# Deferred wait for the per-tile output store in the guarded per-head fallback path, with a credit semaphore for the row buffer

A Trainium2 kernel in raw Bass, reviewed for correctness before it was run.

## The reference

~~~python
import numpy as np
import jax
import jax.numpy as jnp
def _softmax(x, axis=-1):
    return jax.nn.softmax(x, axis=axis)
def _gelu(x):
    return jax.nn.gelu(x, approximate=True)
def _silu(x):
    return jax.nn.silu(x)
def _sigmoid(x):
    return jax.nn.sigmoid(x)
def _layernorm(x, axis=-1, eps=1e-05):
    m = jnp.mean(x, axis=axis, keepdims=True)
    v = jnp.var(x, axis=axis, keepdims=True)
    return (x - m) / jnp.sqrt(v + eps)
def _scatter_add(tgt, idx, src, axis=0):
    return tgt.at[idx].add(src)
def _segment_sum(src, seg, n):
    return jax.ops.segment_sum(src, seg, n)
kernel_name = 'mk_seq_postln_d1_jaxref_r8_489696'
def setup_inputs(seed: int=0):
    np.random.seed(seed)
    _w = jnp.asarray
    def _L0_attn_setup():
        import jax, jax.numpy as jnp
        import numpy as np
        import math
        D_MODEL = 128
        N_HEADS = 16
        DH = D_MODEL // N_HEADS
        THETA = 10000.0
        def _rope_tables(S):
            inv_freq = 1.0 / THETA ** (jnp.arange(0, DH, 2, dtype=jnp.float32) / DH)
            ang = jnp.arange(S, dtype=jnp.float32)[:, None] * inv_freq[None, :]
            cos = jnp.concatenate([jnp.cos(ang), jnp.cos(ang)], axis=-1)
            sin = jnp.concatenate([jnp.sin(ang), jnp.sin(ang)], axis=-1)
            return (cos, sin)
        def _apply_rope(x, cos, sin):
            x1, x2 = jnp.split(x, 2, axis=-1)
            rot = jnp.concatenate([-x2, x1], axis=-1)
            c = cos[None, :, None, :]
            s = sin[None, :, None, :]
            return x * c + rot * s
        key = jax.random.key(seed)
        k1, k2, k3 = jax.random.split(key, 3)
        x = jax.random.normal(k1, (4, 256, D_MODEL), dtype=jnp.float32)
        qkv = 0.01 * jax.random.normal(k2, (3 * D_MODEL, D_MODEL), dtype=jnp.float32)
        wo = 0.01 * jax.random.normal(k3, (D_MODEL, D_MODEL), dtype=jnp.float32)
        return {'x': x, 'qkv': qkv, 'wo': wo}
    _L0_attn_in = _L0_attn_setup()
    def _L0_ffn_setup():
        import jax, jax.numpy as jnp
        import numpy as np
        DIM = 128
        HIDDEN = 384
        SCALE = 1.0 / 127.0
        def _dequant(w_int, dtype):
            return w_int.astype(dtype) * jnp.asarray(SCALE, dtype)
        key = jax.random.key(seed)
        k_x, k_g, k_u, k_d = jax.random.split(key, 4)
        x = jax.random.normal(k_x, (4, 256, DIM), dtype=jnp.float32)
        w_gate = jax.random.randint(k_g, (HIDDEN, DIM), -127, 128, dtype=jnp.int32)
        w_up = jax.random.randint(k_u, (HIDDEN, DIM), -127, 128, dtype=jnp.int32)
        w_down = jax.random.randint(k_d, (DIM, HIDDEN), -127, 128, dtype=jnp.int32)
        return {'x': x, 'w_gate': w_gate, 'w_up': w_up, 'w_down': w_down}
    _L0_ffn_in = _L0_ffn_setup()
    _d = {'L0_attn_x': _L0_attn_in['x'], 'L0_attn_qkv': _L0_attn_in['qkv'], 'L0_attn_wo': _L0_attn_in['wo'], 'L0_ffn_w_gate': _L0_ffn_in['w_gate'], 'L0_ffn_w_up': _L0_ffn_in['w_up'], 'L0_ffn_w_down': _L0_ffn_in['w_down']}
    _x0 = _d['L0_attn_x']
    _d['L0_attn_x'] = jax.random.normal(jax.random.fold_in(jax.random.key(seed), 1), (2, 1024, 128), dtype=_x0.dtype)
    del _x0
    return _d
def reference(L0_attn_x, L0_attn_qkv, L0_attn_wo, L0_ffn_w_gate, L0_ffn_w_up, L0_ffn_w_down):
    def _L0_attn_ref(x, qkv, wo):
        import jax, jax.numpy as jnp
        import numpy as np
        import math
        D_MODEL = 128
        N_HEADS = 16
        DH = D_MODEL // N_HEADS
        THETA = 10000.0
        def _rope_tables(S):
            inv_freq = 1.0 / THETA ** (jnp.arange(0, DH, 2, dtype=jnp.float32) / DH)
            ang = jnp.arange(S, dtype=jnp.float32)[:, None] * inv_freq[None, :]
            cos = jnp.concatenate([jnp.cos(ang), jnp.cos(ang)], axis=-1)
            sin = jnp.concatenate([jnp.sin(ang), jnp.sin(ang)], axis=-1)
            return (cos, sin)
        def _apply_rope(x, cos, sin):
            x1, x2 = jnp.split(x, 2, axis=-1)
            rot = jnp.concatenate([-x2, x1], axis=-1)
            c = cos[None, :, None, :]
            s = sin[None, :, None, :]
            return x * c + rot * s
        B, S, D = x.shape
        QKV = x @ qkv.T
        Q, K, V = jnp.split(QKV, 3, axis=-1)
        q = Q.reshape(B, S, N_HEADS, DH)
        k = K.reshape(B, S, N_HEADS, DH)
        v = V.reshape(B, S, N_HEADS, DH)
        cos, sin = _rope_tables(S)
        q = _apply_rope(q, cos, sin)
        k = _apply_rope(k, cos, sin)
        q = q.transpose(0, 2, 1, 3)
        k = k.transpose(0, 2, 1, 3)
        v = v.transpose(0, 2, 1, 3)
        scores = jnp.einsum('bhsd,bhtd->bhst', q, k) / math.sqrt(float(DH))
        mask = jnp.tril(jnp.ones((S, S), dtype=scores.dtype))
        scores = scores * mask
        scores = jnp.where(scores == 0.0, -jnp.inf, scores)
        attn = jax.nn.softmax(scores, axis=-1)
        out = jnp.einsum('bhst,bhtd->bhsd', attn, v)
        out = out.transpose(0, 2, 1, 3).reshape(B, S, D)
        return out @ wo.T
    def _L0_ffn_ref(x, w_gate, w_up, w_down):
        import jax, jax.numpy as jnp
        import numpy as np
        DIM = 128
        HIDDEN = 384
        SCALE = 1.0 / 127.0
        def _dequant(w_int, dtype):
            return w_int.astype(dtype) * jnp.asarray(SCALE, dtype)
        wg = _dequant(w_gate, x.dtype)
        wu = _dequant(w_up, x.dtype)
        wd = _dequant(w_down, x.dtype)
        gate = jnp.einsum('bsd,hd->bsh', x, wg)
        up = jnp.einsum('bsd,hd->bsh', x, wu)
        h = jax.nn.silu(gate) * up
        return jnp.einsum('bsh,dh->bsd', h, wd)
    x = L0_attn_x
    x = _layernorm(x + _L0_attn_ref(x, L0_attn_qkv, L0_attn_wo), axis=-1)
    x = _layernorm(x + _L0_ffn_ref(x, L0_ffn_w_gate, L0_ffn_w_up, L0_ffn_w_down), axis=-1)
    return x
_drawn_inputs = setup_inputs
def setup_inputs(seed=0):
    import zlib
    import numpy as np
    out = dict(_drawn_inputs(seed))
    spreads = {}
    factors = {'L0_attn_qkv': 8.0, 'L0_attn_wo': 8.0}
    for name, (base, spread) in spreads.items():
        noise = np.random.default_rng([zlib.crc32(name.encode()), seed]).standard_normal(out[name].shape)
        drawn = base * np.exp(spread * noise) if base else spread * noise
        out[name] = jnp.asarray(drawn.astype(out[name].dtype))
    for name, factor in factors.items():
        out[name] = (out[name] * factor).astype(out[name].dtype)
    return out
~~~

## The kernel before

This version passed the check below.

Parts that the change does not touch are left out, as marked.

~~~python
from contextlib import ExitStack
import concourse.bass as bass
from concourse import mybir
F32 = mybir.dt.float32
BF16 = mybir.dt.bfloat16
I32 = mybir.dt.int32
ALU = mybir.AluOpType
ACT = mybir.ActivationFunctionType
AX_X, AX_XYZ = mybir.AxisListType.X, mybir.AxisListType.XYZ
P = 128
B, S, D = 2, 1024, 128
HEADS, DH = 16, 8
HID = 384
NHC = HID // P
C = 512
CT = C // P
HALVES = S // C
NCH = B * HALVES
NT = S // P
SCORE_SCALE = float(DH) ** -0.5
DEQUANT = 1.0 / 127.0
EPS = 1e-5
WINDOW, V_LIMIT = 2.0, 1e12
RING = 3
NP = 8
LAG = 4
SETS, GROUPS = 2, 2
SH = HEADS // SETS
TERMS = 9
ROWS = TERMS * DH
# ... lines 31 to 100 left out
def build(nc, x, qkv, wo, w_gate, w_up, w_down, cos_t, sin_t, out, stacks):
# ... lines 102 to 121 left out
    with ExitStack() as ctx:
        def sb(name, shape, dt=F32):
            return ctx.enter_context(nc.sbuf_tensor(name, shape, dt))
        def sem(name):
            return ctx.enter_context(nc.semaphore(name))
        slots = [ctx.enter_context(nc.psum_tensor(f"slot{i}", [P, 2, C], F32)) for i in range(RING)]
        o_acc = ctx.enter_context(nc.psum_tensor("o_acc", [P, C], F32))
        side = ctx.enter_context(nc.psum_tensor("side", [P, C], F32))
        ident = sb("ident", [P, P])
        x_sb = sb("x_sb", [P, B * NT, P])
        xT = sb("xT", [P, 2, C])
        w_qkv = sb("w_qkv", [P, 3, P])
# ... lines 134 to 146 left out
        ks = sb("ks", [ROWS, SETS, HALVES, SH, C], BF16)
        vs = sb("vs", [P, B * NT, SETS * 4, GROUPS, 32])
        p_sb = sb("p_sb", [P, NP, 2, C])
        o_sb = sb("o_sb", [P, SETS, C])
# ... lines 151 to 200 left out
        tile_rstd = sem("tile_rstd")
        tile_written = sem("tile_written")
        stack_written = [sem(f"stack_written{c}") for c in range(NCH)]
        stacks_loaded = [sem(f"stacks_loaded{k}") for k in range(len(blocks))]
# ... lines 205 to 225 left out
        masked, keep, probs, probsT, low = wide[0], wide[1], wide[2], wide[3], wide[6]
        causal = p_sb[:, 4:6].rearrange("p n a c -> p (n a c)")
        v_head = wide[7][:, 0:NT * DH].rearrange("p (t d) -> p t d", d=DH)
        attn_rows, attnT = wide[7][:, P:2 * P], wide[7][:, 2 * P:3 * P]
        top, shift, den, inv = (wide[7][:, 3 * P + i:3 * P + i + 1] for i in range(4))
        row, row_T = y[:, 0, 0], y[:, 0, 1]
        row_eg, row_h = gu[:, 0, 0, 0:HID], gu[:, 0, 1, 0:HID]
        def flag_of(eng):
            eng.wait_ge(dve_emptied, number(by_dve, ("flag", None)))
            return eng.value_load(flag[0:1, 0:1], min_val=0, max_val=1)
        def careful(eng, head_work, tile_work):
            with eng.Fori(0, B) as b:
                with eng.Fori(0, HALVES) as half:
                    with eng.Fori(0, CT) as t:
                        tiles = b * NT + half * CT + t
                        with eng.Fori(0, HEADS // 2) as pair:
                            with eng.Fori(0, 2) as g:
                                head_work(b, half, t, pair, g, tiles * HEADS + pair * 2 + g)
                        if tile_work is not None:
                            tile_work(tiles)
        def last_product(k):
            return number(slotted, [i for i in scores if i[1:4] == blocks[k]][-1])
        def wait_product(eng, it):
            eng.wait_ge(product_ready, number(slotted, it))
        def wait_emptied(eng, it):
            if it[0] == "score":
                eng.wait_ge(zeros_masked, number(scores, it))
            elif it in by_act:
                eng.wait_ge(act_emptied, number(by_act, it))
            else:
                eng.wait_ge(dve_emptied, number(by_dve, it))
        chunk_rows = x.rearrange("b (c t p) d -> (b c) p t d", c=HALVES, p=P)
        out_rows = out.rearrange("b (c t p) d -> (b c) p t d", c=HALVES, p=P)
        def key_halves(k):
            b, half, st = blocks[k]
            had = {h for bb, h, ss in blocks[:k] if (bb, ss) == (b, st)}
            return [h for h in range(half + 1) if not had or h > max(had)]
        @block.sync
        def _(sp):
            sp.dma_start(w_qkv[:], qkv.rearrange("(t p) d -> p t d", p=P)).then_inc(w_qkv_loaded, 16)
            sp.dma_start(cos_sb[:], cos_t).then_inc(rope_loaded, 16)
            sp.dma_start(sin_sb[:], sin_t).then_inc(rope_loaded, 16)
            sp.dma_start(x_sb[:, CT:2 * CT, :], chunk_rows[1]).then_inc(x_loaded[1], 16)
            sp.dma_start(w_o[:], wo).then_inc(w_o_loaded, 16)
            for c in range(2, NCH):
                sp.dma_start(x_sb[:, c * CT:(c + 1) * CT, :], chunk_rows[c]).then_inc(x_loaded[c], 16)
            for n, w in enumerate((w_gate, w_up)):
                sp.dma_start(w_ffn_i[:, n, :].rearrange("p (t d) -> p t d", t=NHC),
                             w.rearrange("(t p) d -> p t d", p=P)).then_inc(w_ffn_loaded, 16)
            sp.dma_start(w_ffn_i[:, 2, :], w_down).then_inc(w_ffn_loaded, 16)
            for it in plan:
                if it[0] in ("q", "k") and it[1] == 0 or it[0] == "rotate" and it[3] == 7:
                    c = it[1]
                    n = it[2] if it[0] == "rotate" else "qk".index(it[0])
                    for part in range(3):
                        sp.wait_ge(part_ready, 3 * (2 * c + n) + part + 1)
                        sp.dma_start(stacks[c, n, part], parts[:, n, part]).then_inc(stack_written[c], 16)
                if it[0] == "load":
                    k = it[1]
                    b, half, st = blocks[k]
                    if k >= 2:
                        sp.wait_ge(product_ready, last_product(k - 2))
                    mine = slice(st * SH * C, (st + 1) * SH * C)
                    for h in key_halves(k):
                        c = b * HALVES + h
                        sp.wait_ge(stack_written[c], 6 * 16)
                        src = stacks[c, 1].rearrange("t (d h) s -> (t d) (h s)", d=DH)[:, mine]
                        sp.dma_start(ks[:, st, h].rearrange("p h s -> p (h s)"),
                                     src.unsqueeze(0).to_broadcast([3, 3 * DH, SH * C])).then_inc(stacks_loaded[k], 16)
                    c = b * HALVES + half
                    for part in range(3):
                        src = stacks[c, 0, part].rearrange("(d h) s -> d (h s)", d=DH)[:, mine]
                        sp.dma_start(qs[3 * DH * part:3 * DH * (part + 1), k % 2].rearrange("p h s -> p (h s)"),
                                     src.unsqueeze(0).to_broadcast([3, DH, SH * C])).then_inc(stacks_loaded[k], 16)
                if it[0] == "scale" and it[2] == 1:
                    e = finishing.index(it[1])
                    sp.wait_ge(rows_normalised, 2 * e + 2)
                    sp.dma_start(out_rows[it[1]], y[:, e % 2]).then_inc(out_written[e % 2], 16)
            ok = flag_of(sp)
            for i in range(2):
                sp.wait_ge(out_written[i], 16 * NCH // 2)
            def fetch(b, half, t, pair, g, n):
                sp.wait_ge(head_done, n + 1)
                rows_of = lambda c, i: stacks[c, i].rearrange("t (d h) s -> t d h s", d=DH)
                for h in range(HALVES):
                    src = stacks[bass.ds(b * HALVES + h, 1), 1].rearrange("o t (d h) s -> h (o t d) s", d=DH)
                    src = src[bass.ds(pair * 2 + g, 1)].to_broadcast([3, 3 * DH, C])
                    sp.dma_start(ks[:, 0, 0, h], src).then_inc(stacks_fetched, 16)
                for part in range(3):
                    src = stacks[bass.ds(b * HALVES + half, 1), 0, part].rearrange("o (d h) s -> h (o d) s", d=DH)
                    src = src[bass.ds(pair * 2 + g, 1), :, bass.ds(t * P, P)].to_broadcast([3, DH, P])
                    sp.dma_start(qs[3 * DH * part:3 * DH * (part + 1), 0, 0, 0:P], src).then_inc(stacks_fetched, 16)
            def send(tiles):
                sp.wait_ge(tile_rows, 5 * tiles + 5)
                sp.dma_start(out.rearrange("b s d -> (b s) d")[bass.ds(tiles * P, P)], row).then_inc(tile_written, 16)
                sp.wait_ge(tile_written, 16 * tiles + 16)
            with sp.If(ok == 0):
                careful(sp, fetch, send)
        def rotate_step(eng, nce, link, c, n, src, step):
            cs = slice(c % HALVES * C, (c % HALVES + 1) * C)
            if step == 0:
                if n == 1 or c:
                    eng.wait_ge(part_ready, 3 * (2 * c + n))
                link(nce.tensor_tensor(rot[:, 0], src[:], cos_sb[:, cs], ALU.mult))
            elif step in (1, 2):
                lo, hi = ((0, 64), (64, 0))[step - 1]
                link(nce.tensor_tensor(rot[lo:lo + 64, 1], src[hi:hi + 64], sin_sb[hi:hi + 64, cs], ALU.mult))
            elif step == 3:
                link(nce.tensor_tensor(qk[:, n], rot[:, 0], rot[:, 1], ALU.add))
            elif step == 4:
                if c > 0:
                    eng.wait_ge(stack_written[c - 1], 6 * 16)
                nce.tensor_copy(parts[:, n, 0], qk[:, n]).then_inc(part_ready, 1)
            elif step == 5:
                eng.wait_ge(part_ready, 3 * (2 * c + n) + 1)
                link(nce.tensor_tensor(rot[:, 0], qk[:, n], parts[:, n, 0], ALU.subtract))
            elif step == 6:
                nce.tensor_copy(parts[:, n, 1], rot[:, 0]).then_inc(part_ready, 1)
            else:
                eng.wait_ge(part_ready, 3 * (2 * c + n) + 2)
                nce.tensor_tensor(parts[:, n, 2], rot[:, 0], parts[:, n, 1], ALU.subtract).then_inc(part_ready, 1)
        @block.gpsimd
        def _(pool):
            chain = [0]
            def link(ins):
                chain[0] += 1
                ins.then_inc(pool_chain, 1)
                pool.wait_ge(pool_chain, chain[0])
            link(nc.gpsimd.memset(ident[:], 0.0))
            nc.gpsimd.affine_select(out=ident[:], in_=ident[:], compare_op=ALU.not_equal, fill=1.0, base=0,
                                    pattern=[[-1, P]], channel_multiplier=1).then_inc(ident_ready, 1)
            link(nc.gpsimd.memset(vs[:, 0:CT], 0.0))
            for g in range(GROUPS):
                last = nc.gpsimd.memset(vs[:, 0:CT, :, g, 16 + 8 * g:24 + 8 * g], 1.0)
            last.then_inc(vs_preset, 1)
            link(nc.gpsimd.memset(vs[:, CT:B * NT], 0.0))
            for g in range(GROUPS):
                last = nc.gpsimd.memset(vs[:, CT:B * NT, :, g, 16 + 8 * g:24 + 8 * g], 1.0)
            last.then_inc(vs_preset, 1)
            link(nc.gpsimd.memset(minus_half[:], -0.5))
            pool.wait_ge(w_ffn_loaded, 48)
            nc.gpsimd.tensor_scalar(w_ffn, w_ffn_i[:], DEQUANT, None, ALU.mult).then_inc(ffn_dequantised, 1)
            done = {"masks": 0, "rstd": 0, "hidden": 0}
            for it in plan:
                kind = it[0]
                if kind == "rotate":
                    _, c, n, step = it
                    if step == 0:
                        pool.wait_ge(act_emptied, number(by_act, ("qk"[n], c)))
                    if step in (1, 2):
                        pool.wait_ge(causal_masked, done["masks"])
                        if done["rstd"]:
                            pool.wait_ge(rstd_ready, done["rstd"])
                        if done["hidden"]:
                            pool.wait_ge(hidden_ready, done["hidden"])
                    rotate_step(pool, nc.gpsimd, link, c, n, raw[:, n], step)
                elif kind == "score" and it in diagonal:
                    u = scores.index(it)
                    blk = p_sb[:, u % NP].rearrange("p a c -> p (a c)")
                    diag = units[it[2]][it[5]][1]
                    views = {"first": [blk.rearrange("p (a c) -> p a c", a=2)[:, :, 0:P]],
                             "outer": [blk.rearrange("p (a c) -> p a c", a=2)[:, :, lo:lo + P] for lo in (0, 3 * P)],
                             "inner": [blk.rearrange("p (a c) -> p a c", a=4)[:, :, 0:P]]}[diag]
                    pool.wait_ge(zeros_masked, u + 1)
                    for view in views:
                        last = nc.gpsimd.affine_select(out=view, in_=view, compare_op=ALU.is_ge, fill=0.0, base=0,
                                                       pattern=[[0, view.shape[1]], [1, P]], channel_multiplier=-1)
                    last.then_inc(causal_masked, 1)
                    done["masks"] += 1
                elif kind == "stats":
                    n = 2 * finishing.index(it[1]) + it[2]
                    pool.wait_ge(stats_ready, n + 1)
                    nc.gpsimd.tensor_tensor(rstd[:], ve[:], minus_half[:], ALU.pow).then_inc(rstd_ready, 1)
                    done["rstd"] += 1
                elif kind == "gate" and it[1] != tail:
                    m = (3 * finishing.index(it[1]) + it[2]) % 2
                    pool.wait_ge(act_emptied, number(by_act, it))
                    link(nc.gpsimd.tensor_scalar(eg[:, m], eg[:, m], 1.0, 0.5, ALU.add, ALU.mult))
                    link(nc.gpsimd.tensor_tensor(eg[:, m], gu[:, m, 0], eg[:, m], ALU.mult))
                elif kind == "up" and it[1] != tail:
                    e, hc = finishing.index(it[1]), it[2]
                    m = (3 * e + hc) % 2
                    pool.wait_ge(act_emptied, number(by_act, it))
                    if e:
                        pool.wait_ge(product_ready, number(slotted, ("down", finishing[e - 1])))
                    nc.gpsimd.tensor_tensor(hT[:, hc], gu[:, m, 1], eg[:, m], ALU.mult).then_inc(hidden_ready, 1)
                    done["hidden"] += 1
            with pool.If(flag_of(pool) == 0):
                pool.wait_ge(rows_normalised, 2 * NCH)
                nc.gpsimd.memset(causal[:], 1.0).then_inc(mask_ready, 1)
                pool.wait_ge(mask_ready, 1)
                nc.gpsimd.affine_select(out=causal[:], in_=causal[:], compare_op=ALU.is_ge, fill=0.0,
                                        base=(NT - 1) * P, pattern=[[-1, 2 * S]],
                                        channel_multiplier=1).then_inc(mask_ready, 1)
                with pool.Fori(0, B * NT) as tiles:
                    for half in range(2):
                        pool.wait_ge(tile_rows, 5 * tiles + (1, 4)[half])
                        nc.gpsimd.tensor_tensor(rstd[:, 0:1], ve[:, 0:1], minus_half[:, 0:1],
                                                ALU.pow).then_inc(tile_rstd, 1)
        @block.scalar
        def _(act):
# ... lines 427 to 485 left out
            def head(b, half, t, pair, g, n):
# ... lines 487 to 489 left out
                nc.scalar.activation(probsT, slots[1][:].rearrange("p a c -> p (a c)"),
                                     ACT.Copy).then_inc(keys_first, 1)
            def tile(tiles):
                act.wait_ge(tile_products, 5 * tiles + 1)
                nc.scalar.activation(attnT, side[:, 0:P], ACT.Copy).then_inc(tile_copies, 1)
                act.wait_ge(tile_products, 5 * tiles + 3)
                nc.scalar.activation(row_T, side[:, 0:P], ACT.Copy).then_inc(tile_copies, 1)
                act.wait_ge(tile_products, 5 * tiles + 4)
                nc.scalar.activation(row_eg, slots[0][:, 0, 0:HID], ACT.Tanh, scale=0.5).then_inc(tile_copies, 1)
            with act.If(flag_of(act) == 0):
                careful(act, head, tile)
        @block.vector
        def _(dve):
# ... lines 503 to 546 left out
                    if e:
                        wait_product(dve, ("onT", finishing[e - 1]))
                    for g in range(GROUPS):
                        last = nc.vector.tensor_tensor(
                            o_rows[:, :, st].rearrange("p t (j g d) -> p t j g d", g=GROUPS, d=DH)[:, :, :, g],
                            strips[:, :, 8 * g:8 * g + 8].rearrange("p (t j) d -> p t j d", j=4),
                            den_inv[:, st, :, g:g + 1].rearrange("p (t j) o -> p t j o", j=4)
                            .to_broadcast([P, CT, 4, DH]), ALU.mult)
                    last.then_inc(dve_emptied, 1)
                elif kind == "flag":
                    dve.wait_ge(v_checked, NCH)
                    link(nc.vector.tensor_reduce(fast_ok[:, 0:1], in_range[:].rearrange("p a g -> p (a g)"), AX_X, ALU.min))
                    link(nc.vector.tensor_scalar(v_small[:], v_peak[:].rearrange("p c g -> p (c g)"), V_LIMIT, None,
                                                 ALU.is_le))
                    link(nc.vector.tensor_reduce(fast_ok[:, 1:2], v_small[:], AX_X, ALU.min))
                    nc.vector.tensor_tensor(fast_ok[:, 2:3], fast_ok[:, 0:1], fast_ok[:, 1:2],
                                            ALU.mult).then_inc(fast_ok_ready, 1)
                    wait_product(dve, it)
                    link(nc.vector.tensor_reduce(fast_ok[0:1, 3:4], side[0:1, 0:P], AX_X, ALU.min))
                    nc.vector.tensor_copy(flag[:], fast_ok[0:1, 3:4]).then_inc(dve_emptied, 1)
                elif kind in ("proj", "down"):
                    e = finishing.index(it[1])
                    wait_product(dve, it)
                    rows = y[:, e % 2].rearrange("p t d -> p (t d)")
                    if kind == "proj":
                        dve.wait_ge(x_loaded[it[1]], 16)
                        if e >= 2:
                            dve.wait_ge(out_written[e % 2], 16 * (e // 2))
                    other = x_sb[:, it[1] * CT:(it[1] + 1) * CT, :].rearrange("p t d -> p (t d)")
                    nc.vector.tensor_tensor(rows, home(it)[:], other if kind == "proj" else rows,
                                            ALU.add).then_inc(dve_emptied, 1)
                elif kind == "stats":
                    e, which = finishing.index(it[1]), it[2]
                    dve.wait_ge(dve_emptied, number(by_dve, (("proj", "down")[which], it[1])))
                    if 2 * e + which:
                        dve.wait_ge(rows_normalised, 2 * e + which)
                    for t in range(CT):
                        last = nc.vector.bn_stats(st6[:, t], y[:, e % 2, t])
                    link(last)
                    for t in range(CT):
                        last = nc.vector.bn_aggr(mv[:, t], st6[:, t])
                    link(last)
                    nc.vector.tensor_scalar(ve[:], mv[:, :, 1], EPS, None, ALU.add).then_inc(stats_ready, 1)
                elif kind == "scale":
                    e, which = finishing.index(it[1]), it[2]
                    dve.wait_ge(rstd_ready, 2 * e + which + 1)
                    for t in range(CT):
                        last = nc.vector.tensor_scalar(y[:, e % 2, t], y[:, e % 2, t], mv[:, t, 0:1], rstd[:, t:t + 1],
                                                       ALU.subtract, ALU.mult)
                    last.then_inc(rows_normalised, 1)
                elif kind == "up" and it[1] == tail:
                    n = 3 * finishing.index(it[1]) + it[2]
                    dve.wait_ge(act_emptied, number(by_act, ("gate", *it[1:])))
                    link(nc.vector.tensor_scalar(eg[:, n % 2], eg[:, n % 2], 1.0, 0.5, ALU.add, ALU.mult))
                    link(nc.vector.tensor_tensor(eg[:, n % 2], home(("gate", *it[1:]))[:], eg[:, n % 2], ALU.mult))
                    wait_product(dve, it)
                    nc.vector.tensor_tensor(hT[:, it[2]], home(it)[:], eg[:, n % 2], ALU.mult).then_inc(hidden_ready, 1)
            def head(b, half, t, pair, g, n):
                dve.wait_ge(scored, n + 1)
                s = slots[0][:].rearrange("p a c -> p (a c)")
                done = (NT - 1) * P - half * C - t * P
                nc.vector.scalar_tensor_tensor(out=keep, in0=s, scalar=0.0, in1=causal[:, bass.ds(done, S)],
                                               op0=ALU.not_equal, op1=ALU.mult)
                dve.drain()
                nc.vector.tensor_tensor(masked, s, keep, ALU.mult)
                nc.vector.tensor_scalar(low, keep, 1.0, 3e38, ALU.subtract, ALU.mult)
                dve.drain()
                nc.vector.tensor_tensor(masked, masked, low, ALU.add)
                dve.drain()
                nc.vector.tensor_reduce(top, masked, AX_X, ALU.max)
                dve.drain()
                nc.vector.tensor_scalar(shift, top, -SCORE_SCALE, None, ALU.mult).then_inc(maximum_ready, 1)
                nc.vector.tensor_copy(v_head, vs[:].rearrange("p t j g r -> p t j (g r)")
                                      [:, bass.ds(b * NT, NT), bass.ds(pair, 1), bass.ds(g * (32 + DH), DH)]
                                      .rearrange("p t o d -> p t (o d)"))
                dve.wait_ge(exponentiated, n + 1)
                nc.vector.tensor_tensor(probs, probs, keep, ALU.mult)
                dve.drain()
                nc.vector.tensor_reduce(den, probs, AX_X, ALU.add)
                dve.drain()
                nc.vector.reciprocal(inv, den).then_inc(probs_ready, 1)
                dve.wait_ge(summed, n + 1)
                nc.vector.tensor_scalar(attn_rows[:, bass.ds(pair * (2 * DH) + g * DH, DH)], o_acc[:, 0:DH], inv, None,
                                        ALU.mult).then_inc(head_done, 1)
            def norm_stats():
                dve.drain()
                nc.vector.bn_stats(st6[:, 0], row)
                dve.drain()
                nc.vector.bn_aggr(mv[:, 0], st6[:, 0])
                dve.drain()
                nc.vector.tensor_scalar(ve[:, 0:1], mv[:, 0, 1:2], EPS, None, ALU.add).then_inc(tile_rows, 1)
            def norm_scale():
                nc.vector.tensor_scalar(row, row, mv[:, 0, 0:1], rstd[:, 0:1], ALU.subtract,
                                        ALU.mult).then_inc(tile_rows, 1)
            def tile(tiles):
                dve.wait_ge(tile_products, 5 * tiles + 2)
                nc.vector.tensor_tensor(row, side[:, P:2 * P],
                                        x_sb[:, bass.ds(tiles, 1)].rearrange("p o d -> p (o d)"), ALU.add)
                norm_stats()
                dve.wait_ge(tile_rstd, 2 * tiles + 1)
                norm_scale()
                dve.wait_ge(tile_copies, 3 * tiles + 3)
                nc.vector.tensor_scalar(row_eg, row_eg, 1.0, 0.5, ALU.add, ALU.mult)
                dve.drain()
                nc.vector.tensor_tensor(row_eg, slots[0][:, 0, 0:HID], row_eg, ALU.mult)
                dve.drain()
                nc.vector.tensor_tensor(row_h, slots[1][:, 0, 0:HID], row_eg, ALU.mult).then_inc(tile_rows, 1)
                dve.wait_ge(tile_products, 5 * tiles + 5)
                nc.vector.tensor_tensor(row, side[:, 0:P], row, ALU.add)
                norm_stats()
                dve.wait_ge(tile_rstd, 2 * tiles + 2)
                norm_scale()
            with dve.If(flag_of(dve) == 0):
                dve.wait_ge(mask_ready, 2)
                nc.vector.memset(attn_rows, 0.0).then_inc(head_done, 1)
                careful(dve, head, tile)
        @block.tensor
        def _(pe):
            def mm(o, lhsT, rhs, start=True, stop=True, **kw):
                return nc.tensor.matmul(o, lhsT, rhs, start=start, stop=stop, **kw)
            for it in plan:
                kind = it[0]
                if it in side_items[1:]:
                    wait_emptied(pe, side_items[side_items.index(it) - 1])
                if kind == "weights":
                    pe.wait_ge(ident_ready, 1)
                    pe.wait_ge(w_qkv_loaded, 16)
                    for n in range(3):
                        nc.tensor.transpose(side[:, n * P:(n + 1) * P], w_qkv[:, n], ident[:])
                    pe.wait_ge(w_o_loaded, 16)
                    last = nc.tensor.transpose(side[:, 3 * P:4 * P], w_o[:], ident[:])
                elif kind == "xT":
                    c = it[1]
                    pe.wait_ge(x_loaded[c], 16)
                    for t in range(CT):
                        last = nc.tensor.transpose(home(it)[:, t * P:(t + 1) * P], x_sb[:, c * CT + t], ident[:])
                elif kind in ("q", "k"):
                    c, n = it[1], "qk".index(kind)
                    wait_emptied(pe, ("weights",))
                    pe.wait_ge(act_emptied, number(by_act, ("xT", c)))
                    last = mm(home(it)[:], wT[:, n], xT[:, c % 2])
                elif kind == "v":
                    c = it[1]
                    for t in range(CT):
                        last = mm(side[:, t * P:(t + 1) * P], xT[:, c % 2, t * P:(t + 1) * P], wT[:, 2])
                elif kind == "ffnw":
                    pe.wait_ge(ffn_dequantised, 1)
                    for hc in range(NHC):
                        last = nc.tensor.transpose(side[:, hc * P:(hc + 1) * P],
                                                   w_ffn[:, it[1], hc * P:(hc + 1) * P], ident[:])
                elif kind == "score":
                    _, b, half, st, g, n, _ = it
                    k, u = blocks.index((b, half, st)), scores.index(it)
                    if u >= RING:
                        pe.wait_ge(zeros_masked, u - RING + 1)
                    pe.wait_ge(stacks_loaded[k], 16 * (3 + len(key_halves(k))))
                    for jp, jl, i, col, width, first in units[half][n][0]:
                        head = 4 * jp + 2 * jl + g
                        last = mm(home(it)[:, jl, col:col + width],
                                  ks[:, st, i // CT, head, (i % CT) * P:(i % CT + 1) * P],
                                  qs[:, k % 2, head, first:first + width])
                elif kind == "pv":
                    u = it[1]
                    _, b, half, st, g, n, block_ends = scores[u]
                    k = blocks.index((b, half, st))
                    pieces, diag, done = units[half][n]
                    if not done:
                        continue
                    if diag:
                        pe.wait_ge(causal_masked, number(diagonal, scores[u]))
                    else:
                        pe.wait_ge(zeros_masked, u + 1)
                    if g == 0 and done[0] == 0:
                        pe.wait_ge(act_emptied, number(by_act, ("v", b * HALVES + half)))
                        if k:
                            pe.wait_ge(o_copied, k)
                    held = [(u + m, piece) for m in range(-1 if diag != "inner" else 0, 1)
                            for piece in units[half][n + m][0]]
                    for tile in done:
                        for v, (jp, jl, i, col, width, first) in held:
                            if i != tile:
                                continue
                            j = 2 * jp + jl
                            last = mm(o_acc[32 * j:32 * j + 32, first:first + width],
                                      vs[:, b * NT + i, 4 * st + j, g, :],
                                      p_sb[:, v % NP, jl, col:col + width],
                                      start=(g == 0 and i == 0), stop=(block_ends and jp == 1 and jl == 1),
                                      skip_group_check=True)
                    last.then_inc(pv_done, 1 if diag == "inner" else 2)
                elif kind == "oT":
                    e, st = finishing.index(it[1]), it[2]
                    pe.wait_ge(o_copied, 2 * e + st + 1)
                    for t in range(CT):
                        last = nc.tensor.transpose(home(it)[:, t * P:(t + 1) * P], o_sb[:, st, t * P:(t + 1) * P],
                                                   ident[:])
                elif kind == "onT":
                    wait_emptied(pe, ("oT", it[1], 1))
                    for t in range(CT):
                        last = nc.tensor.transpose(home(it)[:, t * P:(t + 1) * P],
                                                   o_rows[:, t].rearrange("p a r -> p (a r)"), ident[:])
                elif kind == "proj":
                    wait_emptied(pe, ("onT", it[1]))
                    for t in range(CT):
                        last = mm(home(it)[:, t * P:(t + 1) * P], o_n[:, t * P:(t + 1) * P], woT[:])
                elif kind == "x1T":
                    e = finishing.index(it[1])
                    pe.wait_ge(rows_normalised, 2 * e + 1)
                    for t in range(CT):
                        last = nc.tensor.transpose(home(it)[:, t * P:(t + 1) * P], y[:, e % 2, t], ident[:])
                elif kind == "flag":
# ... lines 757 to 770 left out
            def head(b, half, t, pair, g, n):
# ... lines 772 to 775 left out
                pe.wait_ge(probs_ready, n + 1)
                for i in range(NT):
                    last = nc.tensor.transpose(slots[1][:, i // CT, (i % CT) * P:(i % CT + 1) * P],
                                               probs[:, i * P:(i + 1) * P], ident[:])
                last.then_inc(transposed, 1)
                pe.wait_ge(keys_first, n + 1)
                for i in range(NT):
                    last = mm(o_acc[:, 0:DH], probsT[:, i * P:(i + 1) * P], v_head[:, i], start=i == 0, stop=i == NT - 1)
                last.then_inc(summed, 1)
            def tile(tiles):
                pe.wait_ge(head_done, HEADS * tiles + HEADS + 1)
                nc.tensor.transpose(side[:, 0:P], attn_rows, ident[:]).then_inc(tile_products, 1)
                pe.wait_ge(tile_copies, 3 * tiles + 1)
                mm(side[:, P:2 * P], attnT, woT[:]).then_inc(tile_products, 1)
                pe.wait_ge(tile_rows, 5 * tiles + 2)
                nc.tensor.transpose(side[:, 0:P], row, ident[:]).then_inc(tile_products, 1)
                pe.wait_ge(tile_copies, 3 * tiles + 2)
                for n in range(2):
                    for hc in range(NHC):
                        cs = slice(hc * P, (hc + 1) * P)
                        last = mm(slots[n][:, 0, cs], ffT[:, n, cs], row_T)
                last.then_inc(tile_products, 1)
                pe.wait_ge(tile_rows, 5 * tiles + 3)
                for hc in range(NHC):
                    cs = slice(hc * P, (hc + 1) * P)
# ... lines 801 to 804 left out
_INS = ["L0_attn_x", "L0_attn_qkv", "L0_attn_wo", "L0_ffn_w_gate", "L0_ffn_w_up", "L0_ffn_w_down"]
# ... lines 806 to 814 left out
def kernel(**inputs):
# ... lines 816 to 822 left out
    for name, a in [(n, inputs[n]) for n in _INS] + [("cos", cos), ("sin", sin)]:
        a = _np.ascontiguousarray(a)
        arrays[f"in_{name}_dram"] = a
        args.append(nc.dram_tensor(f"in_{name}_dram", a.shape, _mybir.dt.from_np(a.dtype), kind="ExternalInput").ap())
    args.append(nc.dram_tensor("out_0_dram", (B, S, D), F32, kind="ExternalOutput").ap())
    args.append(nc.dram_tensor("stacks_dram", (NCH, 2, 3, P, C), BF16, kind="Internal").ap())
# ... lines 829 to 832 left out
~~~

## The change

In the fallback path the sync queue waited for each tile's output store before it began fetching operands for the next tile. The change lets the store stay in flight, and the Vector engine waits on `tile_written` before it overwrites `row`. A memset of `row` gives the first credit of 16, so trip `tiles` waits for `16 * tiles + 16`. The sync queue drains all stores once, after the loops.

~~~diff
--- before.py
+++ after.py
@@ -317,11 +317,11 @@
                     sp.dma_start(qs[3 * DH * part:3 * DH * (part + 1), 0, 0, 0:P], src).then_inc(stacks_fetched, 16)
             def send(tiles):
                 sp.wait_ge(tile_rows, 5 * tiles + 5)
                 sp.dma_start(out.rearrange("b s d -> (b s) d")[bass.ds(tiles * P, P)], row).then_inc(tile_written, 16)
-                sp.wait_ge(tile_written, 16 * tiles + 16)
             with sp.If(ok == 0):
                 careful(sp, fetch, send)
+                sp.wait_ge(tile_written, 16 + 16 * B * NT)
         def rotate_step(eng, nce, link, c, n, src, step):
             cs = slice(c % HALVES * C, (c % HALVES + 1) * C)
             if step == 0:
                 if n == 1 or c:
@@ -638,8 +638,9 @@
             def norm_scale():
                 nc.vector.tensor_scalar(row, row, mv[:, 0, 0:1], rstd[:, 0:1], ALU.subtract,
                                         ALU.mult).then_inc(tile_rows, 1)
             def tile(tiles):
+                dve.wait_ge(tile_written, 16 * tiles + 16)
                 dve.wait_ge(tile_products, 5 * tiles + 2)
                 nc.vector.tensor_tensor(row, side[:, P:2 * P],
                                         x_sb[:, bass.ds(tiles, 1)].rearrange("p o d -> p (o d)"), ALU.add)
                 norm_stats()
@@ -657,8 +658,9 @@
                 dve.wait_ge(tile_rstd, 2 * tiles + 2)
                 norm_scale()
             with dve.If(flag_of(dve) == 0):
                 dve.wait_ge(mask_ready, 2)
+                nc.vector.memset(row, 0.0).then_inc(tile_written, 16)
                 nc.vector.memset(attn_rows, 0.0).then_inc(head_done, 1)
                 careful(dve, head, tile)
         @block.tensor
         def _(pe):
~~~

## The check

The check is the build for the chip, then a run in the instruction-level simulator with its race detector on. The run must end, and the outputs must be finite and agree with the reference within bounds. The ways it can end:

A. it passes
B. a data race: two accesses to the same memory (SBUF, PSUM or DRAM) that nothing orders, a PSUM bank conflict among them
C. a semaphore race: a wait that different increments can meet, or an increment or clear that is not ordered with a wait and can change what the wait sees
D. deadlock or hang: instructions wait on each other for ever, whether the build finds the cycle, the simulator stops, or the run times out
E. NaN or inf turns up in an output or on the way
F. wrong values: finite, but they differ from the reference by more than the check allows
G. a read of memory that was never written or still holds another tile's data, or an access out of bounds
H. the build refuses the kernel: no space, an operand or instruction that the hardware rules do not allow, or a check of the builder such as low-precision accumulation
I. the chip stops the program with an error

## The review, before the run

**Reach of the change.** Every edited line stands under `sp.If(ok == 0)` or `dve.If(flag_of(dve) == 0)`, or in `send` and `tile`, which only `careful` calls. If the flag is 1, the executed instructions are those of the earlier version.

**Semaphore count.** The memset adds 16 and each of B*NT = 16 stores adds 16.
- Trip 0 waits for 16, which only the memset can supply. The first store needs `tile_rows` >= 5, and that follows DVE's trip 0.
- Trip 1 waits for 32, the memset plus store 0. Trip 15 waits for 256.
- SP's last wait is 16 + 256 = 272, the exact total.
- Two stores are never in flight together, because store t+1 needs `tile_rows` from a trip that waited for store t. Partial DMA increments therefore cannot meet a wait early.
- The DMA documentation page of the Trainium skill advises a dedicated semaphore that is 0 at first DMA use. Here it holds 16, but the memset's increment is ordered before every DMA increment, so the arithmetic holds.

**Store against rewrite of `row`.** DVE's first write in a trip now follows `dve.wait_ge(tile_written, 16 * tiles + 16)`. The PE only reads `row`. ACT writes `row_T`, a separate slice. This is safe.

**SP running ahead.** `fetch` still waits `head_done >= n + 1` before it writes `ks` and `qs`, and touches neither `row` nor `out`. Dropping the per-tile wait exposes nothing there.

**Deadlock.** DVE waits for store t-1, which SP issues in its own trip t-1, after DVE's `tile_rows` reaches 5t. SP's fetches for trip t follow that issue without waiting for completion. There is no cycle.

**The place of least trust: the new memset.** `row` is `y[:, 0, 0]`, part of the buffer that the fast path stores with `sp.dma_start(out_rows[it[1]], y[:, e % 2])`.
- For e = 2 that store reads `y[:, 0]` and brings `out_written[0]` to 32.
- DVE's last wait on `out_written[0]` is `16 * (e // 2)` = 16, at e = 2's own proj. At e = 3 it waits on `out_written[1]`.
- `dve.wait_ge(mask_ready, 2)` comes from Pool after `rows_normalised` reaches 8, which says nothing about stores.
- Only SP waits for `out_written[0]` = 32. That used to reach DVE's first `row` write through fetch, score and `tile_products`. The memset now precedes that chain.

If the branch runs, the store's read of `y[:, 0]` and the memset are unordered. Time probably separates them, since all of e = 3's finish lies between, but no semaphore does. A detector that follows ordering would report a data race.

**Does the branch run?** The flag is the minimum of `in_range` and `v_peak <= V_LIMIT`, with `V_LIMIT` = 1e12.
- With qkv scaled by 8, q and k have spread about 0.08 * sqrt(128) = 0.9, so scaled scores have spread about 0.8 and extremes of perhaps 6 or 7. v is of order 1, far below the limit.
- Unshifted exponentials and their row sums are then far from overflow or underflow in fp32.
- The lines that compute `in_range` from `WINDOW` = 2.0 are not shown. A literal bound of 2 on a row sum would reject ordinary 1024-key rows, so a bound in a transformed domain is likelier.
- The heavily scheduled `plan` makes sense only if ordinary inputs keep the flag at 1. The branch is therefore probably skipped, and the fault stays latent.

**Build.** The wait value is an affine loop expression like those already present. The kernel already attaches increments to memsets. An engine increment of 16 is unusual, and no line shown forbids it. Shapes, dtypes and numerics are unchanged.

The verdict turns on the branch: the ordering gap is real, but these inputs most likely do not execute it.

Chances: A 0.57, B 0.34, C 0.03, D 0.01, E 0.005, F 0.01, G 0.005, H 0.025, I 0.005.

Forecast: A

## The result

The version failed with a data race.

~~~text
RaceCondition: Single-core race (core 0)
WRITE(y) without proper synchronization with prior op READ(y) that updates out_written0 to 32, but this WRITE only waited on out_written0 >= 16. The prior op is SDMA packets on HWDGE queue of SP (qSPDynamicHW) engines 0,1,2,3,4,5,6,7,8,9,10,11,12,13,14,15 (#68 on engine 0).
Prior Instruction I-161 :  SP DMACopy wait:S[rows_normalised]>=6 out=[dt.float32@out_0_dram_set+196608:[[128, 128], [16384, 4], [1, 128]]] in=[dt.float32@y_set:[[1024, 128], [128, 4], [1, 128]]] queue=qSPDynamicHW mode=Copy oob_is_err=True cce_op=AluOpType.bypass single_packet=False ant_dge_precooked=True  update:S[out_written0]+=16
Current Instruction I-2066 : DVE Memset out=[dt.float32@y_set:[[1024, 128], [1, 128]]] mode=Const constant=0  update:S[tile_written]+=16
~~~

## The repair

A later version passed the same check. Against the failing version:

~~~diff
--- before.py
+++ after.py
@@ -653,19 +653,19 @@
                 dve.drain()
                 nc.vector.tensor_tensor(row_h, slots[1][:, 0, 0:HID], row_eg, ALU.mult).then_inc(tile_rows, 1)
                 dve.wait_ge(tile_products, 5 * tiles + 5)
                 nc.vector.tensor_tensor(row, side[:, 0:P], row, ALU.add)
                 norm_stats()
                 dve.wait_ge(tile_rstd, 2 * tiles + 2)
                 norm_scale()
             with dve.If(flag_of(dve) == 0):
                 dve.wait_ge(mask_ready, 2)
-                nc.vector.memset(row, 0.0).then_inc(tile_written, 16)
+                nc.vector.memset(attnT, 0.0).then_inc(tile_written, 16)
                 nc.vector.memset(attn_rows, 0.0).then_inc(head_done, 1)
                 careful(dve, head, tile)
         @block.tensor
         def _(pe):
             def mm(o, lhsT, rhs, start=True, stop=True, **kw):
                 return nc.tensor.matmul(o, lhsT, rhs, start=start, stop=stop, **kw)
             for it in plan:
                 kind = it[0]
                 if it in side_items[1:]:
~~~

## Why

**The fault.** The new line `nc.vector.memset(row, 0.0).then_inc(tile_written, 16)` writes `row`, which is `y[:, 0, 0]`. The fast path's output store may still be reading that memory: `sp.dma_start(out_rows[it[1]], y[:, e % 2]).then_inc(out_written[e % 2], 16)`.

**The store in the message.** I-161 waits for `rows_normalised` >= 6. The code waits for `2 * e + 2`, so e = 2. It reads `y[:, 0]`, and as the second store on `out_written[0]` it brings that semaphore to 32.

Its source is `[[1024, 128], [128, 4], [1, 128]]` of `y`. The memset's target is `[[1024, 128], [1, 128]]` of `y`, which is the first of the store's four row tiles.

**What DVE knows at the memset.**
- Its waits on these semaphores are `dve.wait_ge(out_written[e % 2], 16 * (e // 2))`. At e = 2 this asks `out_written[0]` >= 16, so it covers only the e = 0 store. At e = 3 it is on `out_written[1]`. This is the ">= 16" of the message.
- `dve.wait_ge(mask_ready, 2)` follows Pool's `pool.wait_ge(rows_normalised, 2 * NCH)`. That shows that DVE has normalised all rows, not that SP's stores have finished reading them.
- The flag wait is on `dve_emptied`, which says nothing about stores either.

In the code shown, only SP waits for `out_written[0]` = 16 * NCH // 2 = 32. Before the change, DVE's first write of `row` in the branch stood in `tile`, after `tile_products`. PE gives that only after sixteen heads, and SP begins fetching for those heads only after its wait for 32. The memset was placed in front of that chain.

**The repair.** One line changes: the memset now targets `attnT` instead of `row`, and still gives `tile_written` its first 16. DVE's first write in `y` in the branch is again the `tensor_tensor` into `row` inside `tile`, behind SP's wait for 32. This is a cure, because the unordered access is gone.

The zeros were never needed. `row` is fully written by that `tensor_tensor` before use, and `attnT` is fully written by ACT before PE reads it. The memset serves only to carry the increment.

The new target is ordered before ACT's write. ACT waits for `tile_products`, which PE gives after `head_done` reaches HEADS + 1 = 17 in trip 0. DVE raises `head_done` to 17 only after many drains that follow the memset. Earlier users of `wide[7]` are defined partly in lines not printed; the passing run covers them.

The deferred store is not the fault. The wait `16 * tiles + 16`, the removal of the per-tile wait in `send` and SP's last wait for 272 are unchanged in the version that passes.

**Not settled.** Nothing printed says whether the flag was 0 in the failing run, or whether the detector also examines a branch that is not taken. The message shows only that the guarded memset was checked.

## On a chip

The store and the memset are unordered on a chip too, and the architecture page of the Trainium skill calls unsynchronised access to the same memory a real hazard: a late store could send zeros for up to 128 rows. By the code the final output would probably survive, because whenever the memset runs, SP first waits for `out_written` = 32 and `send` then rewrites all 16 tiles of `out`. This rests on the code and was not run.

## The review in hindsight

The review named the exact cause: the e = 2 store, `out_written[0]` at 32, DVE's wait at 16, and the memset ahead of the chain through SP. It then chose A instead of B.

The step that went wrong is "The branch is therefore probably skipped, and the fault stays latent." It assumed that the flag would be 1 on the checked inputs and that a guarded instruction would then escape the detector. Neither was shown. The lines that compute `in_range` are not printed, so the flag's value could not be read off, and the review said so.

What the code did show was an ordering gap with no line to close it. An estimate of score spreads and an argument from how elaborate `plan` is do not close it. The whole edit also lies in the fallback path, so an unproven skip was thin ground for a pass.

The review also did not ask whether the memset's target mattered. The branch overwrites `row` before it reads it, so its zeros served no purpose.

## What to carry to other kernels

When a memset is added only to give a semaphore its first credit, treat it as a real write: list every earlier reader and writer of its target, DMA stores included, and every later access, and find the wait that orders each one. A wait held by another engine protects a write only from the point where a semaphore chain from that engine reaches it, so a write moved ahead of the chain loses the protection. Point such a carrier at memory that has no reader or writer in flight and holds nothing still needed, and check that later accesses are ordered after it. Do not count an ordering gap as harmless because its branch is thought not to run.
